# A change to a kernel

A Trainium2 kernel in Tile for eight cores. Each change is traced through the code before it is run; then its result is given, and at the end why.

## The inputs

From the reference program:

~~~python
kernel_name = 'mk_adj_resnorm_d1_adj_r2_423bc6'
~~~

The reference program's inputs, by name, type and shape, before any split over the cores:

~~~text
x: bfloat16 [16, 512, 384]
adj: bfloat16 [16, 512, 512]
L0_gnn_wq: bfloat16 [384, 384]
L0_gnn_bq: bfloat16 [384]
L0_gnn_wk: bfloat16 [384, 384]
L0_gnn_bk: bfloat16 [384]
L0_gnn_wv: bfloat16 [384, 384]
L0_gnn_bv: bfloat16 [384]
L0_gnn_wo: bfloat16 [384, 384]
L0_gnn_bo: bfloat16 [384]
L0_gnn_w1: bfloat16 [384, 1536]
L0_gnn_b1: bfloat16 [1536]
L0_gnn_w2: bfloat16 [1536, 384]
L0_gnn_b2: bfloat16 [384]
L0_gnn_alpha1: bfloat16 [384]
L0_gnn_gamma1: bfloat16 [384]
L0_gnn_alpha2: bfloat16 [384]
L0_gnn_gamma2: bfloat16 [384]
~~~

## The kernel

This version passes the check below.

~~~python
from contextlib import ExitStack
from concourse import bass, mybir
from concourse.libnrt import PhysicalAddress, get_dma_mask_from_physical, logical_to_physical_core_id
from concourse.masks import make_identity
AF = mybir.ActivationFunctionType
ALU = mybir.AluOpType
BF = mybir.dt.bfloat16
F32 = mybir.dt.float32
ET = mybir.EngineType
NB = 2
N = 512
D = 384
H = 8
DH = 48
F = 1536
KC = D // 128
FB = F // 128
TB = N // 128
EPS = 1e-6
LN_EPS = 1e-5
SCALE = DH ** -0.5
P = "L0_gnn_"
def input_shard_spec():
    c = ("core_a", "core_b", "hbm")
    return {"x": (c, None, None), "adj": (c, None, None)}
def _phys(logical, node):
    return logical_to_physical_core_id(logical, node, trn_type="TRN2")
class Kernel:
    def __init__(self, tc, ins, out):
        self.tc, self.nc, self.ins, self.out = tc, tc.nc, ins, out
    def mm(self, name):
        return self.ps.tile([128, 512], F32, name=name, tag="mm", bufs=3)
    def mmb(self, name):
        return self.ps.tile([128, 512], BF, name=name, tag="mm", bufs=3)
    def load_inputs(self):
        nc, ins, c = self.nc, self.ins, self.const
        self.x = [c.tile([128, TB, D], BF, name=f"x{b}") for b in range(NB)]
        self.adj = [self.att.tile([128, TB, N], BF, name=f"adj{b}") for b in range(NB)]
        self.ident = c.tile([128, 128], BF, name="ident")
        warm = c.tile([128, N], BF, name="warm")
        nc.vector.memset(warm[:], 0.0)
        make_identity(nc, self.ident[:])
        q = nc.sync
        def lx(b):
            q.dma_start(out=self.x[b][:], in_=ins["x"][b].rearrange("(j p) d -> p j d", p=128))
        def la(b):
            q.dma_start(out=self.adj[b][:], in_=ins["adj"][b].rearrange("(j p) k -> p j k", p=128))
        def lw(name, kc, n, pool=None, **kw):
            t = (c if pool is None else pool).tile([128, kc, n], BF, name=name, **kw)
            q.dma_start(out=t[:], in_=ins[P + name].rearrange("(c p) n -> p c n", p=128))
            return t
        for j in range(0, TB, 2):
            q.dma_start(out=self.x[0][:, j:j + 2], in_=ins["x"][0].rearrange("(j p) d -> p j d", p=128)[:, j:j + 2])
        wq0 = lw("wq", KC, D, self.att)
        wk0 = lw("wk", KC, D, self.att)
        rows = c.tile([32, 128], BF, name="rows")
        nc.vector.memset(rows[:], 0.0)
        a = nc.scalar
        for i, nm in enumerate(("bq", "bk")):
            a.dma_start(
                out=rows[4 * i:4 * i + 4, :].rearrange("r (s e) -> r s e", s=2)[:, :, 0:DH],
                in_=ins[P + nm].rearrange("(r s e) -> r s e", s=2, e=DH),
            )
        a.dma_start(out=rows[8:20, :], in_=ins[P + "b1"].rearrange("(r e) -> r e", e=128))
        for i, nm in enumerate(("alpha1", "gamma1", "bv")):
            a.dma_start(out=rows[20 + 3 * i:23 + 3 * i, :], in_=ins[P + nm].rearrange("(r e) -> r e", e=128))
        la(0)
        self.wv = lw("wv", KC, D)
        self.wo = lw("wo", KC, D)
        bc = {}
        for nm in ("bo", "gamma2", "b2", "alpha2"):
            bc[nm] = c.tile([128, D], BF, name=nm + "_bc")
        self.bc = bc
        def lbc(*nms):
            for nm in nms:
                q.dma_start(out=bc[nm][:], in_=ins[P + nm][:].partition_broadcast(128))
        lx(1)
        la(1)
        lbc("bo", "gamma2", "b2", "alpha2")
        self.w1 = lw("w1", KC, F)
        self.w2 = lw("w2", FB, D)
        wp = self.mm("warm_ps")
        for _ in range(9):
            nc.tensor.matmul(wp[:], lhsT=warm[:, 0:128], rhs=warm[:], start=True, stop=True)
        self.wq = c.tile([128, KC, H, 64], BF, name="wqp")
        self.wk = c.tile([128, KC, H, 64], BF, name="wkp")
        nc.vector.memset(self.wq[:, :, :, DH:64], 0.0)
        nc.vector.memset(self.wk[:, :, :, DH:64], 0.0)
        for src, dst in ((wq0, self.wq), (wk0, self.wk)):
            nc.vector.tensor_copy(dst[:, :, :, 0:DH], src[:].rearrange("p c (h e) -> p c h e", e=DH))
        self.rows = rows
        self.cols = c.tile([128, 32], F32, name="cols")
        self.bvc = c.tile([128, KC], BF, name="bvc")
        self.nhalf = c.tile([128, TB], F32, name="nhalf")
        nc.vector.memset(self.nhalf[:], -0.5)
        self.ones = c.tile([128, 1], BF, name="ones")
        nc.vector.memset(self.ones[:], 1.0)
        self.chk = [c.tile([128, 9, TB], F32, name=f"chk{b}") for b in range(NB)]
        self.amin = [c.tile([128, 1], F32, name=f"amin{b}") for b in range(NB)]
        self.xT = [c.tile([128, KC, N], BF, name=f"xT{b}") for b in range(NB)]
        self.x1T = [c.tile([128, KC, N], BF, name=f"x1T{b}") for b in range(NB)]
        self.hT = [c.tile([128, FB, N], BF, name=f"hT{b}") for b in range(NB)]
        self.ctxT = [c.tile([128, KC, N], BF, name=f"ctxT{b}") for b in range(NB)]
        self.r = [c.tile([128, TB, D], BF, name=f"r{b}") for b in range(NB)]
        self.ctx = [c.tile([128, TB, D], BF, name=f"ctx{b}") for b in range(NB)]
        at = self.att
        self.qT = [at.tile([128, H // 2, N], BF, name=f"qT{b}") for b in range(NB)]
        self.kT = [at.tile([128, H // 2, N], BF, name=f"kT{b}") for b in range(NB)]
        self.expA = [at.tile([128, TB, N], BF, name=f"expA{b}") for b in range(NB)]
        self.va = [at.tile([128, TB, H, DH + 1], BF, name=f"va{b}") for b in range(NB)]
        for b in range(NB):
            nc.gpsimd.memset(self.va[b][:, :, :, DH:DH + 1], 1.0)
        self.Ps = {}
    def columns(self):
        nc = self.nc
        pr = self.mmb("rows_ps")
        nc.tensor.transpose(pr[:, 0:32], self.rows[:], self.ident[0:32, 0:32])
        nc.vector.tensor_copy(self.cols[:], pr[:, 0:32])
        nc.vector.tensor_copy(self.bvc[:], pr[:, 26:29])
    def consts_cb(self):
        nc, c = self.nc, self.const
        cp = self.mm("cb_ps")
        for k in range(KC):
            nc.tensor.matmul(cp[:, 0:D], lhsT=self.bvc[:, k:k + 1].to_broadcast([128, 128]), rhs=self.wo[:, k, :], start=k == 0, stop=k == KC - 1)
        self.cb = c.tile([128, D], BF, name="cb")
        nc.vector.tensor_add(self.cb[:], cp[:, 0:D], self.bc["bo"][:])
    def consts_xg(self, b):
        for t in range(TB):
            self.nc.gpsimd.tensor_add(self.x[b][:, t], self.x[b][:, t], self.bc["gamma2"][:])
    def xt(self, b, c):
        nc = self.nc
        p = self.mmb("xT_ps")
        for j in range(TB):
            nc.tensor.transpose(p[:, j * 128:(j + 1) * 128], self.x[b][:, j, c * 128:(c + 1) * 128], self.ident[:])
        i = nc.vector.tensor_copy(self.xT[b][:, c, :], p[:])
        if b == 0 and c == KC - 1:
            self.first = i
    def qk(self, b, hp, which=(0, 1)):
        nc = self.nc
        for i in which:
            w, dst, col = ((self.wq, self.qT[b], 0), (self.wk, self.kT[b], 4))[i]
            p = self.mm("qk_ps")
            for c in range(KC):
                nc.tensor.matmul(p[:], lhsT=w[:, c, 2 * hp:2 * hp + 2, :].rearrange("p h e -> p (h e)"), rhs=self.xT[b][:, c, :], start=c == 0, stop=c == KC - 1)
            bias = self.cols[:, col + hp:col + hp + 1]
            if col:
                nc.scalar.activation(dst[:, hp, :], p[:], AF.Identity, bias=bias)
            else:
                nc.vector.tensor_scalar(out=dst[:, hp, :], in0=p[:], scalar1=bias, scalar2=SCALE, op0=ALU.add, op1=ALU.mult)
    def adjt(self, b, kb):
        nc = self.nc
        p = self.mmb("adjT_ps")
        for j in range(TB):
            nc.tensor.transpose(p[:, j * 128:(j + 1) * 128], self.adj[b][:, j, kb * 128:(kb + 1) * 128], self.ident[:])
        nc.scalar.activation(self.expA[b][:, kb, :], p[:], AF.Exp, accum_out=self.chk[b][:, 8, kb:kb + 1])
    def v(self, b, t):
        nc = self.nc
        p = self.mm("v_ps")
        for c in range(KC):
            nc.tensor.matmul(p[:, 0:D], lhsT=self.xT[b][:, c, t * 128:(t + 1) * 128], rhs=self.wv[:, c, :], start=c == 0, stop=c == KC - 1)
        nc.vector.tensor_copy(self.va[b][:, t, :, 0:DH], p[:, 0:D].rearrange("p (h e) -> p h e", e=DH))
    def score(self, b, hp, kb):
        nc = self.nc
        s = self.ps.tile([128, 2, 512], F32, name="s", tag="s", bufs=2)
        for hh in range(2):
            r = slice(64 * hh, 64 * hh + DH)
            nc.tensor.matmul(s[:, hh, :], lhsT=self.kT[b][r, hp, kb * 128:(kb + 1) * 128], rhs=self.qT[b][r, hp, :], start=True, stop=True)
        e = self.att.tile([128, 2, N], BF, name="e", bufs=6)
        nc.scalar.activation(e[:], s[:], AF.Exp)
        pt = self.att.tile([128, 2, N], BF, name="pt", bufs=10)
        eng = nc.gpsimd if kb == 0 and (b, hp) != (0, 0) else nc.vector
        eng.tensor_mul(pt[:], e[:], self.expA[b][:, kb:kb + 1, :].to_broadcast([128, 2, N]))
        self.Ps[b, hp, kb] = pt
    def scores(self, b, hp):
        for kb in range(TB):
            self.score(b, hp, kb)
    def pv(self, b, hp, hh):
        nc = self.nc
        if hh == 0:
            self.pvt = self.ps.tile([128, 2, TB, DH + 1], F32, name="pv", tag="pv", bufs=1)
        pv = self.pvt
        if True:
            for t in range(TB):
                for i, kb in enumerate((1, 2, 0, 3)):
                    nc.tensor.matmul(pv[:, hh, t, :], lhsT=self.Ps[b, hp, kb][:, hh, t * 128:(t + 1) * 128], rhs=self.va[b][:, kb, 2 * hp + hh, :], start=i == 0, stop=i == TB - 1)
        if hh == 0:
            return
        rz = self.chk[b][:, 2 * hp:2 * hp + 2, :]
        nc.vector.reciprocal(rz, pv[:, :, :, DH])
        self.last_ctx = nc.vector.tensor_mul(
            self.ctx[b][:, :, 2 * hp * DH:(2 * hp + 2) * DH].rearrange("p t (s e) -> p t s e", s=2),
            pv[:, :, :, 0:DH].rearrange("p s t e -> p t s e"),
            rz.rearrange("p s t -> p t s").unsqueeze(3).to_broadcast([128, TB, 2, DH]),
        )
        if hp == H // 2 - 1:
            self.range_check(b)
    def adj_min(self, b):
        with self.tc.issue_after(self.last_ctx.ins):
            self._adj_min(b)
    def _adj_min(self, b):
        nc = self.nc
        src = self.adj[b][:].rearrange("p j k -> p (j k)")
        m = self.att.tile([128, 1024], BF, name="adjm", bufs=1)
        n = 1024
        while n >= 64:
            i = nc.vector.tensor_tensor(out=m[:, 0:n], in0=src[:, 0:n], in1=src[:, n:2 * n], op=ALU.min)
            src = m[:]
            n //= 2
        nc.vector.tensor_reduce(out=self.amin[b][:], in_=m[:, 0:64], axis=mybir.AxisListType.X, op=ALU.min)
    def range_check(self, b):
        nc, sm = self.nc, self.sm
        hi = sm.tile([128, 1], F32, name="rzhi", bufs=2)
        lo = sm.tile([128, 1], F32, name="rzlo", bufs=2)
        t = [sm.tile([128, 1], F32, name=f"rt{i}", bufs=2) for i in range(2)]
        self.okm = sm.tile([128, 1], BF, name="okm", bufs=2)
        rz = self.chk[b][:].rearrange("p h t -> p (h t)")
        nc.vector.tensor_reduce(out=hi[:], in_=rz, axis=mybir.AxisListType.X, op=ALU.max)
        nc.vector.tensor_reduce(out=lo[:], in_=rz, axis=mybir.AxisListType.X, op=ALU.min)
        nc.vector.tensor_scalar(out=t[0][:], in0=hi[:], scalar1=1e13, scalar2=None, op0=ALU.is_le)
        nc.vector.scalar_tensor_tensor(out=t[1][:], in0=lo[:], scalar=1e-30, in1=t[0][:], op0=ALU.is_ge, op1=ALU.mult)
        nc.vector.scalar_tensor_tensor(out=self.okm[:], in0=self.amin[b][:], scalar=-32.0, in1=t[1][:], op0=ALU.is_ge, op1=ALU.mult)
    def safe_flag(self, b):
        nc = self.nc
        cnt = self.const.tile([1, 1], mybir.dt.int32, name=f"cnt{b}")
        p = self.mm("ok_ps")
        nc.tensor.matmul(p[0:1, 0:1], lhsT=self.okm[:], rhs=self.ones[:], start=True, stop=True)
        nc.vector.tensor_copy(cnt[:], p[0:1, 0:1])
        return cnt
    def exact_attn(self, b):
        nc = self.nc
        qT = self.qT[b][:].rearrange("p g n -> p (g n)")
        kT = self.kT[b][:].rearrange("p g n -> p (g n)")
        va = self.va[b][:].rearrange("p t h e -> p t (h e)")
        with self.tc.For_i(0, H // 2, 1) as i:
            qh = self.att.tile([128, N], BF, name="xq", bufs=1)
            kh = self.att.tile([128, N], BF, name="xk", bufs=1)
            vh = self.att.tile([128, TB, 2 * (DH + 1)], BF, name="xv", bufs=1)
            nc.vector.tensor_copy(qh[:], qT[:, bass.ds(i * N, N)])
            nc.vector.tensor_copy(kh[:], kT[:, bass.ds(i * N, N)])
            nc.vector.tensor_copy(vh[:], va[:, :, bass.ds(i * (2 * (DH + 1)), 2 * (DH + 1))])
            for hh in range(2):
                r = slice(64 * hh, 64 * hh + DH)
                for t in range(TB):
                    s = self.mm("xs_ps")
                    nc.tensor.matmul(s[:], lhsT=qh[r, t * 128:(t + 1) * 128], rhs=kh[r, :], start=True, stop=True)
                    sc = self.att.tile([128, N], F32, name="xsc", bufs=1)
                    nc.vector.tensor_add(sc[:], s[:], self.adj[b][:, t, :])
                    nm = self.sm.tile([128, 1], F32, name="xnm", bufs=2)
                    nc.vector.tensor_reduce(out=nm[:], in_=sc[:], axis=mybir.AxisListType.X, op=ALU.max, negate=True)
                    e = self.att.tile([128, N], BF, name="xe", bufs=1)
                    nc.scalar.activation(e[:], sc[:], AF.Exp, bias=nm[:, 0:1])
                    pp = self.mmb("xp_ps")
                    for kb in range(TB):
                        nc.tensor.transpose(pp[:, kb * 128:(kb + 1) * 128], e[:, kb * 128:(kb + 1) * 128], self.ident[:])
                    pT = self.att.tile([128, N], BF, name="xpT", bufs=1)
                    nc.vector.tensor_copy(pT[:], pp[:])
                    o = self.mm("xo_ps")
                    for kb in range(TB):
                        nc.tensor.matmul(o[:, 0:DH + 1], lhsT=pT[:, kb * 128:(kb + 1) * 128], rhs=vh[:, kb, hh * (DH + 1):(hh + 1) * (DH + 1)], start=kb == 0, stop=kb == TB - 1)
                    rz = self.sm.tile([128, 1], F32, name="xrz", bufs=2)
                    nc.vector.reciprocal(rz[:], o[:, DH:DH + 1])
                    nc.vector.tensor_scalar_mul(self.ctx[b][:, t, bass.ds(i * (2 * DH) + hh * DH, DH)], o[:, 0:DH], rz[:, 0:1])
    def fallback(self, b, cnt, redo=None):
        flag = self.nc.values_load(cnt[:], min_val=0, max_val=128)
        with self.tc.If(flag < 128, preferred_fallthrough_block=False):
            self.exact_attn(b)
            if redo:
                redo()
    def rstd(self, ss, n, scale, eps, name):
        nc = self.nc
        v = self.sm.tile([128, TB], F32, name=name + "v", bufs=2)
        o = self.sm.tile([128, TB], F32, name=name + "o", bufs=2)
        nc.vector.tensor_scalar(out=v[:, 0:n], in0=ss, scalar1=scale, scalar2=eps, op0=ALU.mult, op1=ALU.add)
        nc.gpsimd.tensor_tensor(out=o[:, 0:n], in0=v[:, 0:n], in1=self.nhalf[:, 0:n], op=ALU.pow)
        return o
    def ctxt(self, b, c):
        nc = self.nc
        p = self.mmb("ctxT_ps")
        for t in range(TB):
            nc.tensor.transpose(p[:, t * 128:(t + 1) * 128], self.ctx[b][:, t, c * 128:(c + 1) * 128], self.ident[:])
        nc.vector.tensor_copy(self.ctxT[b][:, c, :], p[:])
    def wo_mm(self, b, t):
        nc, r, ctxT = self.nc, self.r[b], self.ctxT[b]
        if t % 2 == 0:
            self.ss = self.sm.tile([128, 2], F32, name="ss", bufs=2)
        junk = self.act.tile([128, D], BF, name="junk", tag="junk", bufs=1)
        p = self.mm("wo_ps")
        tok = slice(t * 128, (t + 1) * 128)
        for c in range(KC):
            nc.tensor.matmul(p[:, 0:D], lhsT=ctxT[:, c, tok], rhs=self.wo[:, c, :], start=c == 0, stop=False, skip_group_check=True)
        for c in range(KC):
            nc.tensor.matmul(p[:, c * 128:(c + 1) * 128], lhsT=self.xT[b][:, c, tok], rhs=self.ident[:], start=False, stop=c == KC - 1, skip_group_check=True)
        nc.vector.tensor_add(r[:, t], p[:, 0:D], self.cb[:])
        nc.scalar.activation(junk[:], r[:, t], AF.Square, accum_out=self.ss[:, t % 2:t % 2 + 1])
        if t % 2:
            rs = self.rstd(self.ss[:], 2, 1.0 / D, EPS, "rs1")
            for i in range(2):
                nc.vector.tensor_scalar_mul(r[:, t - 1 + i], r[:, t - 1 + i], rs[:, i:i + 1])
    def x1t(self, b):
        nc = self.nc
        for c in range(KC):
            p = self.mmb("x1T_ps")
            for t in range(TB):
                nc.tensor.transpose(p[:, t * 128:(t + 1) * 128], self.r[b][:, t, c * 128:(c + 1) * 128], self.ident[:])
            nc.vector.tensor_scalar(out=self.x1T[b][:, c, :], in0=p[:], scalar1=self.cols[:, 20 + c:21 + c], scalar2=self.cols[:, 23 + c:24 + c], op0=ALU.mult, op1=ALU.add)
    def ffn1(self, b, f):
        nc = self.nc
        p = self.mm("f1_ps")
        for c in range(KC):
            nc.tensor.matmul(p[:], lhsT=self.w1[:, c, f * 128:(f + 1) * 128], rhs=self.x1T[b][:, c, :], start=c == 0, stop=c == KC - 1)
        nc.scalar.activation(self.hT[b][:, f, :], p[:], AF.Silu, bias=self.cols[:, 8 + f:9 + f])
    def ffn2(self, b, t, y):
        nc = self.nc
        hT = self.hT[b]
        junk = self.act.tile([128, D], BF, name="junk2", tag="junk", bufs=1)
        p = self.mm("f2_ps")
        tok = slice(t * 128, (t + 1) * 128)
        for f in range(FB):
            nc.tensor.matmul(p[:, 0:D], lhsT=hT[:, f, tok], rhs=self.w2[:, f, :], start=f == 0, stop=False, skip_group_check=True)
        for c in range(KC):
            nc.tensor.matmul(p[:, c * 128:(c + 1) * 128], lhsT=self.x1T[b][:, c, tok], rhs=self.ident[:], start=False, stop=c == KC - 1, skip_group_check=True)
        r2 = self.act.tile([128, D], BF, name="r2", bufs=2)
        nc.vector.tensor_add(r2[:], p[:, 0:D], self.bc["b2"][:])
        ss = self.sm.tile([128, 1], F32, name="ss2", bufs=2)
        nc.scalar.activation(junk[:], r2[:], AF.Square, accum_out=ss[:])
        rs = self.rstd(ss[:], 1, 1.0 / D, EPS, "rs2")
        y0 = self.act.tile([128, D], BF, name="y0", bufs=2)
        nc.vector.scalar_tensor_tensor(out=y0[:], in0=r2[:], scalar=rs[:, 0:1], in1=self.bc["alpha2"][:], op0=ALU.mult, op1=ALU.mult)
        nc.vector.tensor_add(y0[:], y0[:], self.x[b][:, t])
        st = self.sm.tile([128, 6], F32, name="st", bufs=2)
        mv = self.sm.tile([128, 2], F32, name="mv", bufs=2)
        nc.vector.bn_stats(out=st[:], in_=y0[:])
        nc.vector.bn_aggr(out=mv[:], in_=st[:])
        rs3 = self.rstd(mv[:, 1:2], 1, 1.0, LN_EPS, "rs3")
        nc.vector.tensor_scalar(out=y, in0=y0[:], scalar1=mv[:, 0:1], scalar2=rs3[:, 0:1], op0=ALU.subtract, op1=ALU.mult)
def kernel(tc, ins, outs):
    nc = tc.nc
    out = outs[0]
    pieces = [(0, 0, 2), (0, 2, 4)] + [(1, t, t + 1) for t in range(TB)]
    with (
        tc.sbuf_pool(name="const", bufs=1) as const,
        tc.sbuf_pool(name="act", bufs=1) as act,
        tc.sbuf_pool(name="sm", bufs=1) as sm,
        tc.psum_pool(name="ps", bufs=1) as ps,
        ExitStack() as stack,
    ):
        k = Kernel(tc, ins, out)
        k.const, k.act, k.sm, k.ps = const, act, sm, ps
        pid = nc.sync.partition_id()
        y = [const.tile([128, e - s, D], BF, name=f"y{i}") for i, (b, s, e) in enumerate(pieces)]
        attpool = tc.sbuf_pool(name="att", bufs=1)
        k.att = attpool.__enter__()
        k.load_inputs()
        scratch = sm.tile([128, 1], F32, name="scratch")
        def redo():
            for c in range(KC):
                k.ctxt(1, c)
            nc.scalar.activation(scratch[:], k.cols[:, 0:1], AF.Silu)
        def q(b, hp):
            return lambda: k.qk(b, hp, [0])
        def kk(b, hp):
            return lambda: k.qk(b, hp, [1])
        def adjt(b, kb):
            return lambda: k.adjt(b, kb)
        def v(b, t):
            return lambda: k.v(b, t)
        def pv(b, hp, hh):
            return lambda: k.pv(b, hp, hh)
        def xt(b, c):
            return lambda: k.xt(b, c)
        def amin(b):
            return lambda: k.adj_min(b)
        def wo(b, t):
            return lambda: k.wo_mm(b, t)
        def ctxt(b, c):
            return lambda: k.ctxt(b, c)
        def f1(b, f):
            return lambda: k.ffn1(b, f)
        def flag(b):
            def go():
                k.cnt = k.safe_flag(b)
            return go
        def fall(b, r=None):
            return lambda: k.fallback(b, k.cnt, r)
        def x1t(b):
            return lambda: k.x1t(b)
        windows = [
            [[adjt(0, 1), q(0, 1)], [adjt(0, 2), kk(0, 1)], [adjt(0, 3), v(0, 0)], [v(0, 1)]],
            [[q(0, 2)], [kk(0, 2), v(0, 2)], [v(0, 3), pv(0, 0, 0)], [pv(0, 0, 1), xt(1, 0)]],
            [[q(0, 3), amin(0)], [kk(0, 3), xt(1, 1)], [pv(0, 1, 0), xt(1, 2)], [pv(0, 1, 1), adjt(1, 0)]],
            [[q(1, 0), adjt(1, 1)], [kk(1, 0), adjt(1, 2)], [pv(0, 2, 0), v(1, 0)], [pv(0, 2, 1), adjt(1, 3)]],
            [[q(1, 1), amin(1)], [kk(1, 1), v(1, 1)], [v(1, 2), pv(0, 3, 0)], [pv(0, 3, 1), v(1, 3)]],
            [[q(1, 2)], [kk(1, 2), k.consts_cb], [flag(0), pv(1, 0, 0)], [pv(1, 0, 1), fall(0), ctxt(0, 0), ctxt(0, 1)]],
            [[q(1, 3), ctxt(0, 2)], [kk(1, 3)], [wo(0, 0), pv(1, 1, 0)], [pv(1, 1, 1), wo(0, 1)]],
            [[wo(0, 2)], [wo(0, 3)], [ctxt(1, 0), pv(1, 2, 0)], [pv(1, 2, 1), ctxt(1, 1)]],
        ]
        tail = [
            x1t(0), f1(0, 0), pv(1, 3, 0), pv(1, 3, 1), f1(0, 1), f1(0, 2), flag(1), ctxt(1, 2), f1(0, 3), f1(0, 4), fall(1, redo),
            wo(1, 0), wo(1, 1), f1(0, 5), wo(1, 2), wo(1, 3), f1(0, 6), f1(0, 7), f1(0, 8), f1(0, 9), x1t(1), f1(0, 10), f1(0, 11),
        ]
        for c in range(KC):
            k.xt(0, c)
        k.columns()
        with tc.manual_schedule(engines={ET.PE}):
            k.qk(0, 0)
            k.adjt(0, 0)
            for i, w in enumerate(windows):
                for kb in range(TB):
                    k.score(i // 4, i % 4, kb)
                    for step in w[kb]:
                        step()
            for step in tail:
                step()
        k.consts_xg(0)
        k.consts_xg(1)
        attpool.__exit__(None, None, None)
        rxpool = stack.enter_context(tc.sbuf_pool(name="rxp", bufs=1))
        rx = [rxpool.tile([128, 7, e - s, D], BF, name=f"rx{i}") for i, (b, s, e) in enumerate(pieces)]
        with tc.collective(replica_groups=[list(range(8))], shared_outs=[t[:] for t in rx], sems=len(pieces)) as cc:
            def send(i, first=False):
                for arm in tc.SwitchCoreId([ET.Pool], n=256):
                    r = arm.logical % 8
                    base = arm.logical - r
                    if r == 0:
                        if first:
                            cc.wait_entry_barrier(synchronizes=[t[:] for t in rx])
                        continue
                    dp = _phys(base, arm.node_id_4)
                    pa = PhysicalAddress.from_phys(dp)
                    mask = get_dma_mask_from_physical(arm.pa.phys, dp)
                    cc.remote_dma(rx[i][:, r - 1], y[i][:], remote_sem=cc.sems[i], pid=pa.pnc, routing_id=pa.rid, dma_engine_mask=mask)
            for i in range(2):
                k.ffn2(0, 2 * i, y[i][:, 0])
                k.ffn2(0, 2 * i + 1, y[i][:, 1])
                send(i, first=i == 0)
            for f in range(FB):
                k.ffn1(1, f)
            for t in range(TB):
                k.ffn2(1, t, y[2 + t][:, 0])
                send(2 + t)
            for arm in tc.SwitchCoreId([ET.Pool], n=256):
                if arm.logical % 8:
                    continue
                inc = sum(
                    get_dma_mask_from_physical(_phys(arm.logical + s, arm.node_id_4), arm.pa.phys).bit_count()
                    for s in range(1, 8)
                )
                for i in range(len(pieces)):
                    cc.wait_inc(cc.sems[i], inc, acquire=[rx[i][:]])
        o4 = out.rearrange("(r b) (j p) d -> b p r j d", b=NB, p=128)
        for kk in tc.Switch({ET.SP: pid}, n=8):
            if kk:
                continue
            for i, (b, s, e) in enumerate(pieces):
                for j in range(s, e):
                    nc.sync.dma_start(out=o4[b, :, 0, j], in_=y[i][:, j - s])
                    nc.sync.dma_start(out=o4[b, :, 1:8, j], in_=rx[i][:, :, j - s])
~~~

## The check

Each version is built for the chip and then run in the instruction-level simulator with its race detector on. The run must end, and the outputs must be finite and agree with the reference within bounds. A version can fail by a data race, a semaphore race, a deadlock, NaN or inf, wrong values, a read of memory that it has not written, or a refusal by the build. The simulator fills memory that was never written with NaN and refuses most reads of bytes that still belong to an earlier tile. Tile gives a tile its slot at its first write; tiles of one tag take their slots in the order in which the code first writes them, while other ready work may be reordered; a deadlock over slots is found when the kernel is built.

## Change 1, to the kernel above

~~~diff
--- before.py
+++ after.py
@@ -35,7 +35,8 @@
     def load_inputs(self):
         nc, ins, c = self.nc, self.ins, self.const
         self.x = [c.tile([128, TB, D], BF, name=f"x{b}") for b in range(NB)]
-        self.adj = [self.att.tile([128, TB, N], BF, name=f"adj{b}") for b in range(NB)]
+        self.adjT = [self.att.tile([128, TB, N], BF, name=f"adjT{b}") for b in range(NB)]
+        self.xT = [c.tile([128, KC, N], BF, name=f"xT{b}") for b in range(NB)]
         self.ident = c.tile([128, 128], BF, name="ident")
         warm = c.tile([128, N], BF, name="warm")
         nc.vector.memset(warm[:], 0.0)
@@ -44,7 +45,7 @@
         def lx(b):
             q.dma_start(out=self.x[b][:], in_=ins["x"][b].rearrange("(j p) d -> p j d", p=128))
         def la(b):
-            q.dma_start(out=self.adj[b][:], in_=ins["adj"][b].rearrange("(j p) k -> p j k", p=128))
+            q.dma_start_transpose(out=self.adjT[b][:], in_=ins["adj"][b])
         def lw(name, kc, n, pool=None, **kw):
             t = (c if pool is None else pool).tile([128, kc, n], BF, name=name, **kw)
             q.dma_start(out=t[:], in_=ins[P + name].rearrange("(c p) n -> p c n", p=128))
@@ -68,15 +69,17 @@
         self.wv = lw("wv", KC, D)
         self.wo = lw("wo", KC, D)
         bc = {}
-        for nm in ("bo", "gamma2", "b2", "alpha2"):
+        for nm in ("bo", "gamma2", "b2", "alpha2", "alpha1", "gamma1"):
             bc[nm] = c.tile([128, D], BF, name=nm + "_bc")
         self.bc = bc
         def lbc(*nms):
             for nm in nms:
                 q.dma_start(out=bc[nm][:], in_=ins[P + nm][:].partition_broadcast(128))
+        lbc("bo")
+        q.dma_start_transpose(out=self.xT[1][:], in_=ins["x"][1])
+        la(1)
         lx(1)
-        la(1)
-        lbc("bo", "gamma2", "b2", "alpha2")
+        lbc("gamma2", "alpha1", "gamma1", "b2", "alpha2")
         self.w1 = lw("w1", KC, F)
         self.w2 = lw("w2", FB, D)
         wp = self.mm("warm_ps")
@@ -95,12 +98,14 @@
         nc.vector.memset(self.nhalf[:], -0.5)
         self.ones = c.tile([128, 1], BF, name="ones")
         nc.vector.memset(self.ones[:], 1.0)
-        self.chk = [c.tile([128, 9, TB], F32, name=f"chk{b}") for b in range(NB)]
+        self.chk = [c.tile([128, 34], F32, name=f"chk{b}") for b in range(NB)]
         self.amin = [c.tile([128, 1], F32, name=f"amin{b}") for b in range(NB)]
-        self.xT = [c.tile([128, KC, N], BF, name=f"xT{b}") for b in range(NB)]
         self.x1T = [c.tile([128, KC, N], BF, name=f"x1T{b}") for b in range(NB)]
         self.hT = [c.tile([128, FB, N], BF, name=f"hT{b}") for b in range(NB)]
         self.ctxT = [c.tile([128, KC, N], BF, name=f"ctxT{b}") for b in range(NB)]
+        self.g1b2 = c.tile([128, D], BF, name="g1b2")
+        self.xr = [c.tile([128, TB, D], BF, name=f"xr{b}") for b in range(NB)]
+        self.u = self.xr
         self.r = [c.tile([128, TB, D], BF, name=f"r{b}") for b in range(NB)]
         self.ctx = [c.tile([128, TB, D], BF, name=f"ctx{b}") for b in range(NB)]
         at = self.att
@@ -110,7 +115,7 @@
         self.va = [at.tile([128, TB, H, DH + 1], BF, name=f"va{b}") for b in range(NB)]
         for b in range(NB):
             nc.gpsimd.memset(self.va[b][:, :, :, DH:DH + 1], 1.0)
-        self.Ps = {}
+        self.Ps, self.es = {}, {}
     def columns(self):
         nc = self.nc
         pr = self.mmb("rows_ps")
@@ -124,6 +129,15 @@
             nc.tensor.matmul(cp[:, 0:D], lhsT=self.bvc[:, k:k + 1].to_broadcast([128, 128]), rhs=self.wo[:, k, :], start=k == 0, stop=k == KC - 1)
         self.cb = c.tile([128, D], BF, name="cb")
         nc.vector.tensor_add(self.cb[:], cp[:, 0:D], self.bc["bo"][:])
+    def consts_xr(self, b):
+        for t in range(TB):
+            self.nc.gpsimd.tensor_add(self.xr[b][:, t], self.x[b][:, t], self.cb[:])
+    def consts_g1b2(self):
+        self.nc.gpsimd.tensor_add(self.g1b2[:], self.bc["gamma1"][:], self.bc["b2"][:])
+    def resid(self, b, t):
+        nc = self.nc
+        nc.vector.tensor_mul(self.u[b][:, t], self.r[b][:, t], self.bc["alpha1"][:])
+        nc.vector.tensor_add(self.u[b][:, t], self.u[b][:, t], self.g1b2[:])
     def consts_xg(self, b):
         for t in range(TB):
             self.nc.gpsimd.tensor_add(self.x[b][:, t], self.x[b][:, t], self.bc["gamma2"][:])
@@ -143,16 +157,13 @@
             for c in range(KC):
                 nc.tensor.matmul(p[:], lhsT=w[:, c, 2 * hp:2 * hp + 2, :].rearrange("p h e -> p (h e)"), rhs=self.xT[b][:, c, :], start=c == 0, stop=c == KC - 1)
             bias = self.cols[:, col + hp:col + hp + 1]
-            if col:
+            if col and (b, hp) not in ((1, 0), (1, 1)):
                 nc.scalar.activation(dst[:, hp, :], p[:], AF.Identity, bias=bias)
             else:
-                nc.vector.tensor_scalar(out=dst[:, hp, :], in0=p[:], scalar1=bias, scalar2=SCALE, op0=ALU.add, op1=ALU.mult)
-    def adjt(self, b, kb):
-        nc = self.nc
-        p = self.mmb("adjT_ps")
-        for j in range(TB):
-            nc.tensor.transpose(p[:, j * 128:(j + 1) * 128], self.adj[b][:, j, kb * 128:(kb + 1) * 128], self.ident[:])
-        nc.scalar.activation(self.expA[b][:, kb, :], p[:], AF.Exp, accum_out=self.chk[b][:, 8, kb:kb + 1])
+                nc.vector.tensor_scalar(out=dst[:, hp, :], in0=p[:], scalar1=bias, scalar2=1.0 if col else SCALE, op0=ALU.add, op1=ALU.mult)
+    def expa(self, b, half):
+        r = slice(2 * half, 2 * half + 2)
+        self.nc.scalar.activation(self.expA[b][:, r, :], self.adjT[b][:, r, :], AF.Exp, accum_out=self.chk[b][:, 32 + half:33 + half])
     def v(self, b, t):
         nc = self.nc
         p = self.mm("v_ps")
@@ -167,13 +178,13 @@
             nc.tensor.matmul(s[:, hh, :], lhsT=self.kT[b][r, hp, kb * 128:(kb + 1) * 128], rhs=self.qT[b][r, hp, :], start=True, stop=True)
         e = self.att.tile([128, 2, N], BF, name="e", bufs=6)
         nc.scalar.activation(e[:], s[:], AF.Exp)
+        self.es[b, hp, kb] = e
+    def mult(self, b, hp, kb):
+        nc = self.nc
         pt = self.att.tile([128, 2, N], BF, name="pt", bufs=10)
-        eng = nc.gpsimd if kb == 0 and (b, hp) != (0, 0) else nc.vector
-        eng.tensor_mul(pt[:], e[:], self.expA[b][:, kb:kb + 1, :].to_broadcast([128, 2, N]))
+        eng = nc.gpsimd if kb == 0 and (b, hp) not in ((0, 0), (1, 3)) else nc.vector
+        eng.tensor_mul(pt[:], self.es[b, hp, kb][:], self.expA[b][:, kb:kb + 1, :].to_broadcast([128, 2, N]))
         self.Ps[b, hp, kb] = pt
-    def scores(self, b, hp):
-        for kb in range(TB):
-            self.score(b, hp, kb)
     def pv(self, b, hp, hh):
         nc = self.nc
         if hh == 0:
@@ -185,21 +196,16 @@
                     nc.tensor.matmul(pv[:, hh, t, :], lhsT=self.Ps[b, hp, kb][:, hh, t * 128:(t + 1) * 128], rhs=self.va[b][:, kb, 2 * hp + hh, :], start=i == 0, stop=i == TB - 1)
         if hh == 0:
             return
-        rz = self.chk[b][:, 2 * hp:2 * hp + 2, :]
+        rz = self.chk[b][:, 8 * hp:8 * hp + 8].rearrange("p (s t) -> p s t", s=2)
         nc.vector.reciprocal(rz, pv[:, :, :, DH])
         self.last_ctx = nc.vector.tensor_mul(
             self.ctx[b][:, :, 2 * hp * DH:(2 * hp + 2) * DH].rearrange("p t (s e) -> p t s e", s=2),
             pv[:, :, :, 0:DH].rearrange("p s t e -> p t s e"),
             rz.rearrange("p s t -> p t s").unsqueeze(3).to_broadcast([128, TB, 2, DH]),
         )
-        if hp == H // 2 - 1:
-            self.range_check(b)
     def adj_min(self, b):
-        with self.tc.issue_after(self.last_ctx.ins):
-            self._adj_min(b)
-    def _adj_min(self, b):
-        nc = self.nc
-        src = self.adj[b][:].rearrange("p j k -> p (j k)")
+        nc = self.nc
+        src = self.adjT[b][:].rearrange("p j k -> p (j k)")
         m = self.att.tile([128, 1024], BF, name="adjm", bufs=1)
         n = 1024
         while n >= 64:
@@ -213,7 +219,7 @@
         lo = sm.tile([128, 1], F32, name="rzlo", bufs=2)
         t = [sm.tile([128, 1], F32, name=f"rt{i}", bufs=2) for i in range(2)]
         self.okm = sm.tile([128, 1], BF, name="okm", bufs=2)
-        rz = self.chk[b][:].rearrange("p h t -> p (h t)")
+        rz = self.chk[b][:]
         nc.vector.tensor_reduce(out=hi[:], in_=rz, axis=mybir.AxisListType.X, op=ALU.max)
         nc.vector.tensor_reduce(out=lo[:], in_=rz, axis=mybir.AxisListType.X, op=ALU.min)
         nc.vector.tensor_scalar(out=t[0][:], in0=hi[:], scalar1=1e13, scalar2=None, op0=ALU.is_le)
@@ -222,6 +228,7 @@
     def safe_flag(self, b):
         nc = self.nc
         cnt = self.const.tile([1, 1], mybir.dt.int32, name=f"cnt{b}")
+        self.range_check(b)
         p = self.mm("ok_ps")
         nc.tensor.matmul(p[0:1, 0:1], lhsT=self.okm[:], rhs=self.ones[:], start=True, stop=True)
         nc.vector.tensor_copy(cnt[:], p[0:1, 0:1])
@@ -231,6 +238,8 @@
         qT = self.qT[b][:].rearrange("p g n -> p (g n)")
         kT = self.kT[b][:].rearrange("p g n -> p (g n)")
         va = self.va[b][:].rearrange("p t h e -> p t (h e)")
+        adj = self.att.tile([128, TB, N], BF, name="xadj", bufs=1)
+        nc.sync.dma_start(out=adj[:], in_=self.ins["adj"][b].rearrange("(j p) k -> p j k", p=128))
         with self.tc.For_i(0, H // 2, 1) as i:
             qh = self.att.tile([128, N], BF, name="xq", bufs=1)
             kh = self.att.tile([128, N], BF, name="xk", bufs=1)
@@ -244,7 +253,7 @@
                     s = self.mm("xs_ps")
                     nc.tensor.matmul(s[:], lhsT=qh[r, t * 128:(t + 1) * 128], rhs=kh[r, :], start=True, stop=True)
                     sc = self.att.tile([128, N], F32, name="xsc", bufs=1)
-                    nc.vector.tensor_add(sc[:], s[:], self.adj[b][:, t, :])
+                    nc.vector.tensor_add(sc[:], s[:], adj[:, t, :])
                     nm = self.sm.tile([128, 1], F32, name="xnm", bufs=2)
                     nc.vector.tensor_reduce(out=nm[:], in_=sc[:], axis=mybir.AxisListType.X, op=ALU.max, negate=True)
                     e = self.att.tile([128, N], BF, name="xe", bufs=1)
@@ -287,15 +296,15 @@
         p = self.mm("wo_ps")
         tok = slice(t * 128, (t + 1) * 128)
         for c in range(KC):
-            nc.tensor.matmul(p[:, 0:D], lhsT=ctxT[:, c, tok], rhs=self.wo[:, c, :], start=c == 0, stop=False, skip_group_check=True)
-        for c in range(KC):
-            nc.tensor.matmul(p[:, c * 128:(c + 1) * 128], lhsT=self.xT[b][:, c, tok], rhs=self.ident[:], start=False, stop=c == KC - 1, skip_group_check=True)
-        nc.vector.tensor_add(r[:, t], p[:, 0:D], self.cb[:])
+            nc.tensor.matmul(p[:, 0:D], lhsT=ctxT[:, c, tok], rhs=self.wo[:, c, :], start=c == 0, stop=c == KC - 1)
+        nc.vector.tensor_add(r[:, t], p[:, 0:D], self.xr[b][:, t])
         nc.scalar.activation(junk[:], r[:, t], AF.Square, accum_out=self.ss[:, t % 2:t % 2 + 1])
-        if t % 2:
-            rs = self.rstd(self.ss[:], 2, 1.0 / D, EPS, "rs1")
-            for i in range(2):
-                nc.vector.tensor_scalar_mul(r[:, t - 1 + i], r[:, t - 1 + i], rs[:, i:i + 1])
+    def wo_rs(self, b):
+        self.rs = self.rstd(self.ss[:], 2, 1.0 / D, EPS, "rs1")
+    def wo_sc(self, b, h):
+        r = self.r[b]
+        for i in range(2):
+            self.nc.vector.tensor_scalar_mul(r[:, 2 * h + i], r[:, 2 * h + i], self.rs[:, i:i + 1])
     def x1t(self, b):
         nc = self.nc
         for c in range(KC):
@@ -316,11 +325,9 @@
         p = self.mm("f2_ps")
         tok = slice(t * 128, (t + 1) * 128)
         for f in range(FB):
-            nc.tensor.matmul(p[:, 0:D], lhsT=hT[:, f, tok], rhs=self.w2[:, f, :], start=f == 0, stop=False, skip_group_check=True)
-        for c in range(KC):
-            nc.tensor.matmul(p[:, c * 128:(c + 1) * 128], lhsT=self.x1T[b][:, c, tok], rhs=self.ident[:], start=False, stop=c == KC - 1, skip_group_check=True)
+            nc.tensor.matmul(p[:, 0:D], lhsT=hT[:, f, tok], rhs=self.w2[:, f, :], start=f == 0, stop=f == FB - 1)
         r2 = self.act.tile([128, D], BF, name="r2", bufs=2)
-        nc.vector.tensor_add(r2[:], p[:, 0:D], self.bc["b2"][:])
+        nc.vector.tensor_add(r2[:], p[:, 0:D], self.u[b][:, t])
         ss = self.sm.tile([128, 1], F32, name="ss2", bufs=2)
         nc.scalar.activation(junk[:], r2[:], AF.Square, accum_out=ss[:])
         rs = self.rstd(ss[:], 1, 1.0 / D, EPS, "rs2")
@@ -356,63 +363,61 @@
             for c in range(KC):
                 k.ctxt(1, c)
             nc.scalar.activation(scratch[:], k.cols[:, 0:1], AF.Silu)
+        def L(f, *args):
+            return lambda: f(*args)
         def q(b, hp):
-            return lambda: k.qk(b, hp, [0])
+            return L(k.qk, b, hp, [0])
         def kk(b, hp):
-            return lambda: k.qk(b, hp, [1])
-        def adjt(b, kb):
-            return lambda: k.adjt(b, kb)
+            return L(k.qk, b, hp, [1])
         def v(b, t):
-            return lambda: k.v(b, t)
+            return L(k.v, b, t)
         def pv(b, hp, hh):
-            return lambda: k.pv(b, hp, hh)
-        def xt(b, c):
-            return lambda: k.xt(b, c)
-        def amin(b):
-            return lambda: k.adj_min(b)
-        def wo(b, t):
-            return lambda: k.wo_mm(b, t)
-        def ctxt(b, c):
-            return lambda: k.ctxt(b, c)
+            return L(k.pv, b, hp, hh)
         def f1(b, f):
-            return lambda: k.ffn1(b, f)
+            return L(k.ffn1, b, f)
         def flag(b):
             def go():
                 k.cnt = k.safe_flag(b)
             return go
         def fall(b, r=None):
             return lambda: k.fallback(b, k.cnt, r)
-        def x1t(b):
-            return lambda: k.x1t(b)
+        amin, wo, wors, wosc, ctxt, x1t = [
+            (lambda f: (lambda *a: L(f, *a)))(f) for f in (k.adj_min, k.wo_mm, k.wo_rs, k.wo_sc, k.ctxt, k.x1t)
+        ]
+        xr, xg, ea, u, g1b2, cb = [
+            (lambda f: (lambda *a: L(f, *a)))(f) for f in (k.consts_xr, k.consts_xg, k.expa, k.resid, k.consts_g1b2, k.consts_cb)
+        ]
         windows = [
-            [[adjt(0, 1), q(0, 1)], [adjt(0, 2), kk(0, 1)], [adjt(0, 3), v(0, 0)], [v(0, 1)]],
-            [[q(0, 2)], [kk(0, 2), v(0, 2)], [v(0, 3), pv(0, 0, 0)], [pv(0, 0, 1), xt(1, 0)]],
-            [[q(0, 3), amin(0)], [kk(0, 3), xt(1, 1)], [pv(0, 1, 0), xt(1, 2)], [pv(0, 1, 1), adjt(1, 0)]],
-            [[q(1, 0), adjt(1, 1)], [kk(1, 0), adjt(1, 2)], [pv(0, 2, 0), v(1, 0)], [pv(0, 2, 1), adjt(1, 3)]],
-            [[q(1, 1), amin(1)], [kk(1, 1), v(1, 1)], [v(1, 2), pv(0, 3, 0)], [pv(0, 3, 1), v(1, 3)]],
-            [[q(1, 2)], [kk(1, 2), k.consts_cb], [flag(0), pv(1, 0, 0)], [pv(1, 0, 1), fall(0), ctxt(0, 0), ctxt(0, 1)]],
+            [[ea(0, 1), q(0, 1)], [kk(0, 1)], [v(0, 0), v(0, 1)], [v(0, 2)]],
+            [[q(0, 2), v(0, 3)], [kk(0, 2)], [pv(0, 0, 0), cb()], [pv(0, 0, 1), xr(0)]],
+            [[q(0, 3), amin(0)], [kk(0, 3)], [pv(0, 1, 0), q(1, 0)], [pv(0, 1, 1), ea(1, 0)]],
+            [[kk(1, 0)], [q(1, 1), ea(1, 1)], [pv(0, 2, 0), v(1, 0)], [pv(0, 2, 1), amin(1)]],
+            [[kk(1, 1), xr(1)], [v(1, 1)], [pv(0, 3, 0), v(1, 2)], [pv(0, 3, 1), v(1, 3)]],
+            [[q(1, 2)], [kk(1, 2)], [flag(0), pv(1, 0, 0)], [pv(1, 0, 1), fall(0), ctxt(0, 0), ctxt(0, 1)]],
             [[q(1, 3), ctxt(0, 2)], [kk(1, 3)], [wo(0, 0), pv(1, 1, 0)], [pv(1, 1, 1), wo(0, 1)]],
-            [[wo(0, 2)], [wo(0, 3)], [ctxt(1, 0), pv(1, 2, 0)], [pv(1, 2, 1), ctxt(1, 1)]],
+            [[wo(0, 2), wors(0)], [wosc(0, 0), wo(0, 3)], [ctxt(1, 0), wors(0), pv(1, 2, 0)], [pv(1, 2, 1), wosc(0, 1), ctxt(1, 1)]],
         ]
         tail = [
-            x1t(0), f1(0, 0), pv(1, 3, 0), pv(1, 3, 1), f1(0, 1), f1(0, 2), flag(1), ctxt(1, 2), f1(0, 3), f1(0, 4), fall(1, redo),
-            wo(1, 0), wo(1, 1), f1(0, 5), wo(1, 2), wo(1, 3), f1(0, 6), f1(0, 7), f1(0, 8), f1(0, 9), x1t(1), f1(0, 10), f1(0, 11),
+            x1t(0), f1(0, 0), pv(1, 3, 0), pv(1, 3, 1), f1(0, 1), f1(0, 2), g1b2(), flag(1), ctxt(1, 2), f1(0, 3), f1(0, 4), xg(0), fall(1, redo),
+            wo(1, 0), wo(1, 1), f1(0, 5), wors(1), wo(1, 2), wosc(1, 0), wo(1, 3), f1(0, 6), wors(1), u(0, 0), f1(0, 7), wosc(1, 1), u(0, 1), f1(0, 8),
+            f1(0, 9), x1t(1), f1(0, 10), f1(0, 11), u(0, 2), u(0, 3), xg(1),
         ]
         for c in range(KC):
             k.xt(0, c)
         k.columns()
-        with tc.manual_schedule(engines={ET.PE}):
+        with tc.manual_schedule(engines={ET.PE, ET.DVE, ET.Activation, ET.Pool}):
             k.qk(0, 0)
-            k.adjt(0, 0)
+            k.expa(0, 0)
             for i, w in enumerate(windows):
                 for kb in range(TB):
                     k.score(i // 4, i % 4, kb)
                     for step in w[kb]:
                         step()
+                    k.mult(i // 4, i % 4, kb)
             for step in tail:
                 step()
-        k.consts_xg(0)
-        k.consts_xg(1)
+        for t in range(TB):
+            k.resid(1, t)
         attpool.__exit__(None, None, None)
         rxpool = stack.enter_context(tc.sbuf_pool(name="rxp", bufs=1))
         rx = [rxpool.tile([128, 7, e - s, D], BF, name=f"rx{i}") for i, (b, s, e) in enumerate(pieces)]
~~~

### Trace

1. Hunks in order.
- `load_inputs`: `adj` becomes `adjT` (att pool, [128,4,512] BF). `xT` is allocated earlier. `la` and `xT[1]` use `dma_start_transpose` on the sync queue. Rows `alpha1`/`gamma1` are broadcast, and the load order changes.
- `chk` becomes [128,34]. `g1b2`, `xr` and the alias `u` are added, with `consts_xr`, `consts_g1b2`, `resid`.
- `qk`: K for (1,0) and (1,1) moves to VectorE. `adjt` becomes `expa`, one ACTIVATE per half.
- `score` is split into `score` and `mult`, linked through `es`.
- `pv`: `rz` indexes the flat `chk`, and `range_check` moves into `safe_flag`. `adj_min` loses `issue_after`.
- `exact_attn` loads its own `xadj`.
- `wo_mm`: the identity matmuls go and `xr` is added instead. Scaling splits into `wo_rs` and `wo_sc`.
- `ffn2`: the identity matmuls go and `u` replaces `b2`.
- `kernel`: new windows and tail; `manual_schedule` covers PE, DVE, Activation and Pool; `resid(1, t)` follows the tail.

2. Transposing loads. For `xT[1]`, a [512,384] source goes to [128,3,512]; for `adjT[b]`, [512,512] goes to [128,4,512]. Element counts match. Are dtype and engine legal? The Trainium skill asks for a 2-byte dtype, an SBUF destination and HWDGE issue. The tiles are BF, the same sources were loaded by sync without a cast, and the queue is sync. All three transposes sit on that one stream, so the corruption between two transposing streams cannot arise. The remote writes begin only in the collective, where core 0's barrier names `rx`. Its tiles reuse att space after the readers of `adjT`, whose transposes have then landed. This closes.

3. SBUF bytes per partition.
- const: x 6144, xT 6144, ident/warm/rows 1536, wv+wo 4608, bc 4608, w1+w2 18432, wqp+wkp 6144, small tiles about 610, x1T 6144, hT 24576, ctxT 6144, g1b2 768, xr 6144, r 6144, ctx 6144, cb 768, cnt 64, y 6144. The sum is about 111264.
- act: 3840.
- att: adjT 8192, wq/wk 4608, qT+kT 16384, expA 8192, va 6272, e 12288, pt 20480, adjm 2048, xadj 4096, and the exact-path tiles 6944. The sum is 89504.
- sm: about 1100.

The total is about 205700, against about 208 KiB. It fits. PSUM is 3 banks (`mm`) + 4 (`s`) + 1 (`pv`) = 8, as before.

4. `chk`. `rz` takes columns 8*hp..8*hp+7, so hp=0 takes 0..7 and hp=3 takes 24..31. `expa` writes 32 and 33. The `range_check` reductions over 34 columns find all of them written: `flag(0)` is in window 5, after `pv(0, 3, 1)` in window 4 and `ea(0, 1)` in window 0. `amin(0)` is in window 2. For b=1, `flag(1)` follows `pv(1, 3, 1)`, and `amin(1)` is in window 3. This closes.

5. Slots under four manual engines. Window 0 makes 4 `pt`; window 1 makes 2 more before `pv(0, 0, 0)`, and the eighth is made after `pv(0, 0, 1)`. At most 8 are live, under the 10. Each `e` is consumed at the end of its own kb, under 6. Each `mm` tile's reader is emitted in the same step as its writer, so program order on all four engines agrees with the slot order. `pv` is read by VectorE in the hh=1 step, before the next window's hh=0. No cycle appears.

6. Who writes `xr`? `cb()` runs in window 1 kb=2 and sets `self.cb`; `xr(0)` follows at kb=3 and `xr(1)` in window 4. `wo(0, 0)` is in window 6. `xg(0)` comes in the tail after `xr(0)`, so `x` is still plain when read. `resid` overwrites `xr[b][t]` through `u` only after `wo_mm` has read it: `u(0, 0)` is late in the tail, and `resid(1, t)` is after the tail. `g1b2()` precedes `u(0, 0)`. This closes.

7. `wo_mm`, `wo_rs`, `wo_sc`. The unchanged lines are `if t % 2 == 0:` and `self.ss = self.sm.tile([128, 2], F32, name="ss", bufs=2)`. Each call writes one column: `accum_out=self.ss[:, t % 2:t % 2 + 1]`. `wo_rs` reads both: `self.rstd(self.ss[:], 2, 1.0 / D, EPS, "rs1")`. Is `self.ss` the finished pair when `wo_rs` runs?
- b=1, tail: `wo(1, 0), wo(1, 1), f1(0, 5), wors(1), wo(1, 2)`. The first `wors(1)` sees the pair of tokens 0 and 1. Then come `wo(1, 2), wosc(1, 0), wo(1, 3), f1(0, 6), wors(1)`, which also sees a full pair.
- b=0, window 6: `wo(0, 0)` makes the first `ss` and writes column 0; `wo(0, 1)` writes column 1. No `wors` follows there.
- b=0, window 7 kb=0: `[wo(0, 2), wors(0)]`. `wo(0, 2)` has t % 2 == 0, so it rebinds `self.ss` to a second tile and writes only its column 0. `wors(0)` then reads `ss[:, 0:2]` of that second tile. Column 1 is written only by `wo(0, 3)`, at kb=1.

8. Could reordering put `wo(0, 3)`'s write ahead? The read is traced first and the write later, so the write must follow the read. VectorE and ScalarE are also held in manual order. Could column 1 hold older data? The tag has `bufs=2`, the pool is opened before all of this, and this is only the second `ss` tile, so its slot has never been used. Column 1 is memory nobody has written. The first `ss` tile's sums are never read at all.

9. Consequence. The `tensor_scalar` in `rstd` reads the unwritten column, which the simulator holds as NaN. The `pow` on Pool passes it on, and `wosc(0, 0)` multiplies `r[0][:, 1]` by it. Even without that, block 0 would be scaled by token block 2's statistic. The second `wors(0)`, at kb=2, finds a full tile.

10. Remaining places. `ffn2` reads `u[0]`, filled by four `u(0, t)`, and `u[1]`, filled after the tail. `exact_attn` loads `xadj` before its loop. The K path on VectorE uses `scalar2=1.0`, which leaves (p + bias). No further fault.

11. Weighing. One fault is certain on every schedule: the first `wors(0)` reads column 1 of the second `ss` tile before any write. It is met as a read of never-written bytes, ahead of the NaN it spreads to the outputs. Nothing earlier in the build or the run appears to stop the kernel. The forecast is a failure by unwritten memory, with NaN as the nearby alternative name.

Verdict before the run: it reads memory that it has not written, or goes out of bounds (chance of passing: 3 in 100).

### Result

The version read memory that it had not written, or went out of bounds.

~~~text
concourse.bass_interp.WorkerFailure: Worker process crashed during simulation: 1 (exit code 1), 2 (exit code 1), 3 (exit code 1), 4 (exit code 1), 5 (exit code 1), 6 (exit code 1), 7 (exit code 1), 8 (exit code 1)
Worker 1 raised RuntimeError: Attempt to read data for sbuf tensor ss_1071 (id: 178) accessed memory that's partially uninitialized
(The other workers' errors are in this exception's `raised`, and on stderr.)
~~~

## Trying a fix

Step 7 found this fault: `ss_1071`, partially uninitialized in worker 1, is the second `ss` tile, with column 0 of 2 written when the first `wors(0)` reads it. Putting `wors(0)` ahead of `wo(0, 2)` supplies the complete first pair, as the tail does for block 1.

~~~diff
--- before.py
+++ after.py
@@ -396,5 +396,5 @@
             [[q(1, 2)], [kk(1, 2)], [flag(0), pv(1, 0, 0)], [pv(1, 0, 1), fall(0), ctxt(0, 0), ctxt(0, 1)]],
             [[q(1, 3), ctxt(0, 2)], [kk(1, 3)], [wo(0, 0), pv(1, 1, 0)], [pv(1, 1, 1), wo(0, 1)]],
-            [[wo(0, 2), wors(0)], [wosc(0, 0), wo(0, 3)], [ctxt(1, 0), wors(0), pv(1, 2, 0)], [pv(1, 2, 1), wosc(0, 1), ctxt(1, 1)]],
+            [[wors(0), wo(0, 2)], [wosc(0, 0), wo(0, 3)], [ctxt(1, 0), wors(0), pv(1, 2, 0)], [pv(1, 2, 1), wosc(0, 1), ctxt(1, 1)]],
         ]
         tail = [
~~~

The first `wors(0)` now reads both columns from `wo(0, 0)` and `wo(0, 1)`, and `wosc(0, 0)` uses that result before the second `wors(0)` rebinds `self.rs`. The second pair is complete at kb=2. No tile or byte is added, and both tags still rotate over 2 slots. The remaining risk is a fault after this read, in the tail, the transposed layouts' values or the collective; the traced orders there hold, so passing is likely. Chance of passing: 88 in 100.

The patched version passed the check.

The run confirms that the patched version finishes with its outputs within bounds, in the simulator only; it was not run on a chip. The swap cures the fault: block 0's first pair is now used, and every part of the change is kept. The forecast's "both tags" undercounts: `ss`, `rs1v` and `rs1o` each have `bufs=2`. The printed code shows no other place to mend.

## Why change 1 failed

The rule comes from the code: a step that reads `self.ss` sees whichever tile the latest even `t` bound, so `wors` must stand after the odd `t` of its pair and before the next even one. Before the change, `wo_mm` called `rstd` itself under `if t % 2:`, after both columns were written and before any rebinding.

A chip would be harmed too: row tile 0 would be scaled by row tile 2's statistic and row tile 1 by leftover bytes (not run).

The trace in hindsight. Step 7 decided it, and step 8 rightly ruled out older data in the slot.

Step 5's words "before the next window's hh=0" do not cover the last case: `pv(1, 2, 1)` is in window 7, and the next hh=0 is `pv(1, 3, 0)` in the tail. The order is the same there, so its conclusion stands.

Step 3's total is the trace's own; the failing run reached simulation, so space was not refused. The patched version's pass is consistent with the conclusions of steps 2 to 6, in the simulator only.

To carry over. When a fused step is split into separately scheduled steps that share state through an attribute such as `self.ss`, replay the schedule and check which tile the attribute names, and which columns are written, at each read.
